# A change to a kernel

A Trainium2 kernel in raw Bass. Each change is traced through the code before it is run; then its result is given, and at the end why.

## The inputs

From the reference program:

~~~python
kernel_name = 'mk_conv_preact_d1_conv_nchw256_r4_664ca6'
_drawn_inputs = setup_inputs
def setup_inputs(seed: int=0):
    np.random.seed(seed)
    _w = jnp.asarray
    def _rec_inputs():
        import jax
        import jax.numpy as jnp
        _gk = jax.random.key(seed)
        x = -0.0003929 + 0.9999 * jax.random.normal(jax.random.fold_in(_gk, 1), (16, 64, 16, 16), jnp.float32)
        return x
    x = _rec_inputs()
    def _L0_conv_setup():
        import jax, jax.numpy as jnp
        import numpy as np
        HEADS = 8
        DIM_HEAD = 16
        DIM = 64
        HIDDEN = HEADS * DIM_HEAD
        EPS = 1e-05
        def group_norm(x, w, b, groups, eps=EPS):
            B, C, H, W = x.shape
            xg = x.reshape(B, groups, C // groups, H, W)
            mu = xg.mean(axis=(2, 3, 4), keepdims=True)
            var = xg.var(axis=(2, 3, 4), keepdims=True)
            xg = (xg - mu) * jax.lax.rsqrt(var + eps)
            x = xg.reshape(B, C, H, W)
            return x * w[None, :, None, None] + b[None, :, None, None]
        key = jax.random.key(seed)
        ks = jax.random.split(key, 4)
        B, H, W = (16, 16, 16)
        x = jax.random.normal(ks[0], (B, DIM, H, W), dtype=jnp.float32)
        qkv_w = jax.random.normal(ks[1], (3 * HIDDEN, DIM), dtype=jnp.float32) * 0.02
        qkv_b = jnp.zeros((3 * HIDDEN,), dtype=jnp.float32)
        out_w = jax.random.normal(ks[2], (DIM, HIDDEN), dtype=jnp.float32) * 0.02
        out_b = jnp.zeros((DIM,), dtype=jnp.float32)
        gn1_w = jnp.ones((DIM,), dtype=jnp.float32)
        gn1_b = jnp.zeros((DIM,), dtype=jnp.float32)
        gn2_w = jnp.ones((DIM,), dtype=jnp.float32)
        gn2_b = jnp.zeros((DIM,), dtype=jnp.float32)
        return {'x': x, 'gn1_w': gn1_w, 'gn1_b': gn1_b, 'qkv_w': qkv_w, 'qkv_b': qkv_b, 'out_w': out_w, 'out_b': out_b, 'gn2_w': gn2_w, 'gn2_b': gn2_b}
    _L0_conv_all = _L0_conv_setup()
    _L0_conv_in = {k: v for k, v in _L0_conv_all.items() if k in ('gn1_w', 'gn1_b', 'qkv_w', 'qkv_b', 'out_w', 'out_b', 'gn2_w', 'gn2_b')}
    del _L0_conv_all
    return {'x': x, 'L0_conv_gn1_w': _L0_conv_in['gn1_w'], 'L0_conv_gn1_b': _L0_conv_in['gn1_b'], 'L0_conv_qkv_w': _L0_conv_in['qkv_w'], 'L0_conv_qkv_b': _L0_conv_in['qkv_b'], 'L0_conv_out_w': _L0_conv_in['out_w'], 'L0_conv_out_b': _L0_conv_in['out_b'], 'L0_conv_gn2_w': _L0_conv_in['gn2_w'], 'L0_conv_gn2_b': _L0_conv_in['gn2_b']}
def setup_inputs(seed=0):
    import zlib
    import numpy as np
    out = dict(_drawn_inputs(seed))
    spreads = {'L0_conv_gn1_w': (1.0, 0.6),
     'L0_conv_gn1_b': (0.0, 0.507),
     'L0_conv_qkv_b': (0.0, 0.1),
     'L0_conv_out_b': (0.0, 0.1),
     'L0_conv_gn2_w': (1.0, 0.2),
     'L0_conv_gn2_b': (0.0, 0.1)}
    factors = {'L0_conv_qkv_w': 3.233}
    for name, (base, spread) in spreads.items():
        noise = np.random.default_rng([zlib.crc32(name.encode()), seed]).standard_normal(out[name].shape)
        drawn = base * np.exp(spread * noise) if base else spread * noise
        out[name] = jnp.asarray(drawn.astype(out[name].dtype))
    for name, factor in factors.items():
        out[name] = (out[name] * factor).astype(out[name].dtype)
    return out
~~~

## The kernel

This version passes the check below.

~~~python
import numpy as np
import concourse.bass as bass
import concourse.mybir as mybir
from contextlib import ExitStack
F32 = mybir.dt.float32
F32R = mybir.dt.float32r
ALU = mybir.AluOpType
ACT = mybir.ActivationFunctionType
AX = mybir.AxisListType
IMAGES, CHANNELS, SIDE = 16, 64, 16
PIX = SIDE * SIDE
HEADS, DIM = 8, 16
HIDDEN = HEADS * DIM
PAIRS = IMAGES // 2
P = 2 * CHANNELS
CHUNKS = PIX // 128
BLOCKS = 2 * CHUNKS
GROUPS = 32
GROUP_CH = CHANNELS // GROUPS
EPS = 1e-5
QSCALE = DIM ** -0.5
GROUPED = ((0, 1), (1, 3), (3, 5), (5, 8))
GN_STEPS = 6
DMA = 16
GN1_W, GN1_B, OUT_B, GN2_W, GN2_B, LOW_ROW, PARAMS = range(7)
CENTER, AVG_IMAGE, HEAD_MASK, MATRICES = range(4)
Q, KV = slice(0, HIDDEN), slice(HIDDEN, 3 * HIDDEN)
FOLDS = CHANNELS + 1
IMAGE_SIZE = CHANNELS * PIX
WARM = (5, 6, 2, 2, 4)
def attention_kernel(nc, x, params, weights, b_qkv, matrices, out):
    ctx = ExitStack()
    with ctx:
        def sb(name, shape, dt=F32):
            return ctx.enter_context(nc.sbuf_tensor(name, shape, dt))
        def sem(name):
            return ctx.enter_context(nc.semaphore(name))
        def bank(name, shape):
            return ctx.enter_context(nc.psum_tensor(name, shape, F32))
        x_sb = sb("x_sb", [P, PAIRS, PIX])
        par_avg = sb("par_avg", [P, PARAMS + P])
        par, avg_group = par_avg[:, 0:PARAMS], par_avg[:, PARAMS:PARAMS + P]
        mats = sb("mats", [P, MATRICES, P])
        w_all = sb("w_all", [P, 3 * HIDDEN + FOLDS])
        w_f, wo_sb = w_all[:, 0:3 * HIDDEN], w_all[:, 3 * HIDDEN:]
        brow = sb("brow", [P, 3 * HIDDEN])
        bhigh = sb("bhigh", [P, 3 * HIDDEN], F32R)
        bsplit = sb("bsplit", [P, 3 * HIDDEN], F32R)
        ones = sb("ones", [P, 512], F32R)
        scales = sb("scales", [P, 512], F32R)
        xstat = sb("xstat", [P, PAIRS, 6])
        xmv = sb("xmv", [P, PAIRS, 2])
        dev = sb("dev", [P, PAIRS])
        dev2 = sb("dev2", [P, PAIRS])
        gvar = sb("gvar", [P, PAIRS])
        pow_in = sb("pow_in", [P, PAIRS, 2])
        rstd = sb("rstd", [P, PAIRS, 2])
        minus_half = sb("minus_half", [P, 2 * PAIRS])
        coef_a = sb("coef_a", [P, PAIRS])
        mean_a = sb("mean_a", [P, PAIRS])
        coef_b = sb("coef_b", [P, PAIRS])
        coef_p = sb("coef_p", [P, PAIRS])
        mean_r = sb("mean_r", [P, PAIRS])
        rest0 = sb("rest0", [P, PAIRS])
        xn = sb("xn", [P, 2, PIX])
        kmx = sb("kmx", [128, BLOCKS * HEADS])
        ek = sb("ek", [128, 2, BLOCKS * HIDDEN])
        tree = sb("tree", [128, BLOCKS * HEADS, 8])
        tree2 = sb("tree2", [128, BLOCKS * HEADS, 4])
        tree3 = sb("tree3", [128, BLOCKS * HEADS, 2])
        ks = sb("ks", [128, 2, BLOCKS * HEADS])
        rks = sb("rks", [128, BLOCKS * HEADS])
        vs = sb("vs", [128, 2, BLOCKS * HIDDEN])
        nqmax = sb("nqmax", [HIDDEN, 2, 2])
        eq = sb("eq", [HIDDEN, 2, 2, PIX])
        qs = sb("qs", [HIDDEN, 2, 2])
        rq = sb("rq", [HIDDEN, 2, 2])
        ctxm = sb("ctxm", [HIDDEN, 2, HIDDEN])
        fold = sb("fold", [HIDDEN, 2, 2, FOLDS])
        obc = sb("obc", [P, 1])
        nb = sb("nb", [P, 2])
        oc = sb("oc", [P, 2, PIX])
        osq = sb("osq", [P, PIX])
        ssq = sb("ssq", [P, 2])
        ve = sb("ve", [P, 2])
        orstd = sb("orstd", [P, 2])
        coef_o = sb("coef_o", [P, 2])
        skip = sb("skip", [P, PAIRS, PIX])
        res = sb("res", [P, PAIRS, PIX])
        kv_ps = [bank(f"kv_ps{u}", [128, 2, CHUNKS, 2, HEADS, DIM]) for u in range(2)]
        q_ps = bank("q_ps", [128, 2, 2, PIX])
        o_ps = [bank(f"o_ps{u}", [128, 512]) for u in range(2)]
        MEAN, VAR = PIX, PIX + 1
        gavg_banks = (o_ps[0], o_ps[1]) * 2
        x_in = [sem(f"x_in{n}") for n in range(len(GROUPED))]
        par_in, mats_in, w_in, b_in = (sem(n) for n in ("par_in", "mats_in", "w_in", "b_in"))
        b_zero, ones_ready = sem("b_zero"), sem("ones_ready")
        w_ready, bhigh_ready, b_ready = sem("w_ready"), sem("bhigh_ready"), sem("b_ready")
        wsum_step, wsum_ready = sem("wsum_step"), sem("wsum_ready")
        obc_done, obc_ready = sem("obc_done"), sem("obc_ready")
        xstat_ready, xmv_ready, gavg_done = sem("xstat_ready"), sem("xmv_ready"), sem("gavg_done")
        gn_step, pow_ready, rstd_ready = sem("gn_step"), sem("pow_ready"), sem("rstd_ready")
        coef_ready, xn_ready = sem("coef_ready"), sem("xn_ready")
        kv_done = [sem(f"kv_done{n}") for n in range(2)]
        q_done = [sem(f"q_done{n}") for n in range(2)]
        kmax_ready, ksub_ready, kexp_ready = sem("kmax_ready"), sem("ksub_ready"), sem("kexp_ready")
        tree_step = sem("tree_step")
        ksum_ready, rks_ready, vs_ready = sem("ksum_ready"), sem("rks_ready"), sem("vs_ready")
        qmax_ready, qexp_ready, rq_ready = sem("qmax_ready"), sem("qexp_ready"), sem("rq_ready")
        ctx_done, ctxm_ready, fold_done, fold_ready = (
            sem("ctx_done"), sem("ctxm_ready"), sem("fold_done"), sem("fold_ready"))
        out_done, nb_ready = sem("out_done"), sem("nb_ready")
        ssq_ready, oc_ready, var_done = sem("ssq_ready"), sem("oc_ready"), sem("var_done")
        ve_ready, gn2_ready, coef_o_ready = sem("ve_ready"), sem("gn2_ready"), sem("coef_o_ready")
        skip_ready, res_ready = sem("skip_ready"), sem("res_ready")
        stored = sem("stored")
        def rows(image):
            return slice(image * CHANNELS, (image + 1) * CHANNELS)
        def folded(image):
            return slice(image * FOLDS, (image + 1) * FOLDS)
        def context_of(r):
            return o_ps[r][:, PIX:PIX + 2 * HIDDEN].rearrange("p (i d) -> p i d", i=2)
        def there(p):
            return 0 <= p < PAIRS
        def wait(eng, semaphore, value):
            if value > 0:
                eng.wait_ge(semaphore, value)
        def group_of(p):
            return next(g for g, (a, b) in enumerate(GROUPED) if p < b)
        def of(tensor, p):
            return tensor[:, p:p + 1]
        block = ctx.enter_context(nc.Block())
        @block.sync
        def _(sp):
            x_pair = x.rearrange("(p b) c n -> p (b c) n", b=2)
            o_pair = out.rearrange("(p b) c n -> p (b c) n", b=2)
            for n, (a, b) in enumerate(GROUPED):
                sp.dma_start(x_sb[:, a:b, :], x_pair[a:b].rearrange("p c n -> c p n")).then_inc(x_in[n], DMA)
            for p in range(PAIRS):
                sp.wait_ge(res_ready, p + 1)
                sp.dma_start(o_pair[p], res[:, p, :]).then_inc(stored, DMA)
            sp.wait_ge(stored, DMA * PAIRS)
        @block.gpsimd
        def _(pool):
            nc.gpsimd.memset(brow[:], 0.0).then_inc(b_zero, 1)
            nc.gpsimd.memset(minus_half[:], -0.5)
            nc.gpsimd.memset(ones[:].bitcast(F32), 1.0).then_inc(ones_ready, 1)
            nc.gpsimd.memset(scales[:].bitcast(F32), QSCALE).then_inc(ones_ready, 1)
            def group_rstd(g):
                a, b = GROUPED[g]
                pool.wait_ge(pow_ready, g + 1)
                nc.gpsimd.tensor_tensor(
                    rstd[:, a:b, :], pow_in[:, a:b, :],
                    minus_half[:, 2 * a:2 * b].rearrange("p (a t) -> p a t", t=2),
                    ALU.pow).then_inc(rstd_ready, 1)
            def key_sums(p):
                if not 0 <= p < PAIRS - 1:
                    return
                r = p % 2
                pool.wait_ge(kexp_ready, p + 1)
                wait(pool, tree_step, 3 * p)
                e = ek[:, r, :].rearrange("p (g d) -> p g d", d=DIM)
                nc.gpsimd.tensor_tensor(tree[:], e[:, :, 0:8], e[:, :, 8:16], ALU.add).then_inc(tree_step, 1)
                pool.wait_ge(tree_step, 3 * p + 1)
                nc.gpsimd.tensor_tensor(tree2[:], tree[:, :, 0:4], tree[:, :, 4:8],
                                        ALU.add).then_inc(tree_step, 1)
                pool.wait_ge(tree_step, 3 * p + 2)
                wait(pool, ksum_ready, p)
                nc.gpsimd.tensor_tensor(tree3[:], tree2[:, :, 0:2], tree2[:, :, 2:4],
                                        ALU.add).then_inc(tree_step, 1)
                pool.wait_ge(tree_step, 3 * p + 3)
                wait(pool, rks_ready, p - 1)
                nc.gpsimd.tensor_tensor(ks[:, r, :], tree3[:, :, 0], tree3[:, :, 1],
                                        ALU.add).then_inc(ksum_ready, 1)
            def gn2_scale(p):
                if not there(p):
                    return
                r = p % 2
                pool.wait_ge(ve_ready, p + 1)
                wait(pool, coef_o_ready, p - 1)
                nc.gpsimd.tensor_tensor(orstd[:, r:r + 1], ve[:, r:r + 1], minus_half[:, 0:1],
                                        ALU.pow).then_inc(gn2_ready, 1)
            def residual(p):
                if not there(p):
                    return
                pool.wait_ge(coef_ready, group_of(p) + 1)
                nc.gpsimd.tensor_scalar(skip[:, p, :], x_sb[:, p, :], of(coef_p, p), of(rest0, p),
                                        ALU.mult, ALU.add).then_inc(skip_ready, 1)
            pool.wait_ge(par_in, DMA)
            group_rstd(0)
            group_rstd(1)
            group_rstd(2)
            key_sums(0)
            group_rstd(3)
            for i in range(1, PAIRS):
                gn2_scale(i - 3)
                residual(i - 1)
                key_sums(i)
            gn2_scale(PAIRS - 3)
            residual(PAIRS - 1)
            gn2_scale(PAIRS - 2)
            gn2_scale(PAIRS - 1)
        @block.scalar
        def _(act):
            act.dma_start(par_avg[:], params).then_inc(par_in, DMA)
            act.dma_start(w_all[:, 0:3 * HIDDEN + CHANNELS], weights).then_inc(w_in, DMA)
            act.wait_ge(b_zero, 1)
            act.dma_start(brow[0:97:32, :], b_qkv).then_inc(b_in, DMA)
            act.dma_start(mats[:], matrices).then_inc(mats_in, DMA)
            act.preload_act_table(ACT.Exp)
            def bias_high():
                act.wait_ge(b_in, DMA)
                nc.scalar.activation(bhigh[:], brow[:], ACT.Copy).then_inc(bhigh_ready, 1)
            def affine(p):
                if not there(p):
                    return
                act.wait_ge(coef_ready, group_of(p) + 1)
                for image in range(2):
                    wait(act, kv_done[image], p - 1)
                    wait(act, q_done[image], p - 1)
                nc.scalar.activation(xn[:, p % 2, :], x_sb[:, p, :], ACT.Identity, bias=of(coef_b, p),
                                     scale=of(coef_a, p)).then_inc(xn_ready, 1)
            def key_exp(p):
                if not there(p):
                    return
                r = p % 2
                act.wait_ge(ksub_ready, p + 1)
                nc.scalar.activation(ek[:, r, :], ek[:, r, :], ACT.Exp).then_inc(kexp_ready, 1)
            def query_exp(p):
                if not there(p):
                    return
                r = p % 2
                act.wait_ge(qmax_ready, p + 1)
                wait(act, out_done, p - 1)
                wait(act, rq_ready, p - 1)
                for image in range(2):
                    last = nc.scalar.activation(eq[:, r, image, :], q_ps[:, image, 0, :], ACT.Exp,
                                                bias=nqmax[:, r, image:image + 1],
                                                accum_out=qs[:, r, image:image + 1])
                last.then_inc(qexp_ready, 1)
            def fold_copy(p):
                if not there(p):
                    return
                r = p % 2
                act.wait_ge(fold_done, p + 1)
                act.wait_ge(rq_ready, p + 1)
                wait(act, out_done, p - 1)
                for image in range(2):
                    last = nc.scalar.activation(fold[:, r, image, :], o_ps[r][:, folded(image)],
                                                ACT.Copy, scale=rq[:, r, image:image + 1])
                last.then_inc(fold_ready, 1)
            def squares(p):
                if not there(p):
                    return
                r = p % 2
                act.wait_ge(out_done, p + 1)
                act.wait_ge(nb_ready, p + 1)
                wait(act, var_done, p - 1)
                nc.scalar.activation(osq[:], o_ps[r][:, 0:PIX], ACT.Square, bias=of(nb, r),
                                     accum_out=of(ssq, r)).then_inc(ssq_ready, 1)
            def centred(p):
                if not there(p):
                    return
                r = p % 2
                wait(act, res_ready, p - 1)
                nc.scalar.activation(oc[:, r, :], o_ps[r][:, 0:PIX], ACT.Identity,
                                     bias=of(nb, r)).then_inc(oc_ready, 1)
            affine(0)
            bias_high()
            affine(1)
            key_exp(0)
            query_exp(0)
            for i in range(1, PAIRS):
                fold_copy(i - 2)
                affine(i + 1)
                squares(i - 2)
                centred(i - 2)
                key_exp(i)
                query_exp(i)
            fold_copy(PAIRS - 2)
            squares(PAIRS - 2)
            centred(PAIRS - 2)
            fold_copy(PAIRS - 1)
            squares(PAIRS - 1)
            centred(PAIRS - 1)
        @block.tensor
        def _(pe):
            def warm_up(count, to):
                for n in range(count):
                    nc.tensor.matmul(to, ones[:, 0:128], ones[:], start=True, stop=True,
                                     skip_group_check=True)
            def group_average(g):
                a, b = GROUPED[g]
                pe.wait_ge(xmv_ready, g + 1)
                wait(pe, coef_ready, g - 1)
                nc.tensor.matmul(gavg_banks[g][:, 0:2 * (b - a)], avg_group,
                                 xmv[:, a:b, :], start=True, stop=True).then_inc(gavg_done, 1)
            def keys_values(p):
                if not there(p):
                    return
                r = p % 2
                pe.wait_ge(xn_ready, p + 1)
                wait(pe, vs_ready, p - 1)
                for image in range(2):
                    nc.tensor.matmul(kv_ps[r][:, image, :, :, :, :], ones[rows(image), 0:128],
                                     bsplit[rows(image), KV].unsqueeze(1).broadcast_to(
                                         [CHANNELS, CHUNKS, 2 * HIDDEN]),
                                     start=True, stop=False, skip_group_check=True)
                for chunk in range(CHUNKS):
                    for image in range(2):
                        ins = nc.tensor.matmul(kv_ps[r][:, image, chunk, :, :, :],
                                               xn[rows(image), r, chunk * 128:(chunk + 1) * 128],
                                               w_f[rows(image), KV], start=False, stop=(chunk == CHUNKS - 1),
                                               skip_group_check=True)
                        if chunk == CHUNKS - 1:
                            ins.then_inc(kv_done[image], 1)
            def queries(p):
                if not there(p):
                    return
                r = p % 2
                wait(pe, qexp_ready, p)
                for image in range(2):
                    nc.tensor.matmul(q_ps[:, image, 0, :], bsplit[rows(image), Q], scales[rows(image), 0:PIX],
                                     start=True, stop=False, skip_group_check=True)
                for image in range(2):
                    nc.tensor.matmul(q_ps[:, image, 0, :], w_f[rows(image), Q], xn[rows(image), r, :],
                                     start=False, stop=True, skip_group_check=True).then_inc(q_done[image], 1)
            def context(p):
                if not there(p):
                    return
                r = p % 2
                pe.wait_ge(vs_ready, p + 1)
                wait(pe, oc_ready, p - 1)
                for blk in range(BLOCKS):
                    image, chunk = divmod(blk, CHUNKS)
                    cols = slice(blk * HIDDEN, (blk + 1) * HIDDEN)
                    ins = nc.tensor.matmul(context_of(r)[:, image, :], vs[:, r, cols], ek[:, r, cols],
                                           start=(blk == 0), stop=(chunk == CHUNKS - 1), skip_group_check=True)
                ins.then_inc(ctx_done, 1)
            def folds(p):
                if not there(p):
                    return
                pe.wait_ge(ctxm_ready, p + 1)
                for image in range(2):
                    ins = nc.tensor.matmul(o_ps[p % 2][:, folded(image)], ctxm[:, image, :], wo_sb,
                                           start=(image == 0), stop=True, skip_group_check=True)
                ins.then_inc(fold_done, 1)
            def means(p):
                if not there(p):
                    return
                r = p % 2
                pe.wait_ge(fold_ready, p + 1)
                for image in range(2):
                    nc.tensor.matmul(o_ps[r][rows(image), MEAN:MEAN + 1],
                                           qs[:, r, image:image + 1].broadcast_to([HIDDEN, CHANNELS]),
                                           fold[:, r, image, CHANNELS:FOLDS], start=True, stop=True,
                                           skip_group_check=True)
            def outputs(p):
                if not there(p):
                    return
                r = p % 2
                pe.wait_ge(fold_ready, p + 1)
                pe.wait_ge(qexp_ready, p + 1)
                for image in range(2):
                    ins = nc.tensor.matmul(o_ps[r][rows(image), 0:PIX], fold[:, r, image, 0:CHANNELS],
                                           eq[:, r, image, :], start=True, stop=True, skip_group_check=True)
                ins.then_inc(out_done, 1)
            def variance(p):
                if not there(p):
                    return
                r = p % 2
                pe.wait_ge(ssq_ready, p + 1)
                pe.wait_ge(oc_ready, p + 1)
                nc.tensor.matmul(o_ps[r][:, VAR:VAR + 1], mats[:, AVG_IMAGE, :], of(ssq, r),
                                 start=True, stop=True, skip_group_check=True).then_inc(var_done, 1)
            early = kv_ps[1][:, 0, :, :, :, :]
            pe.wait_ge(ones_ready, 2)
            warm_up(WARM[0], early)
            pe.wait_ge(par_in, DMA)
            group_average(0)
            warm_up(WARM[1], early)
            group_average(1)
            pe.wait_ge(w_ready, 1)
            pe.wait_ge(b_ready, 1)
            keys_values(0)
            queries(0)
            group_average(2)
            warm_up(WARM[2], early)
            keys_values(1)
            group_average(3)
            pe.wait_ge(mats_in, DMA)
            pe.wait_ge(coef_ready, 3)
            nc.tensor.matmul(o_ps[0][:, 0:1], mats[:, CENTER, :], par[:, OUT_B:OUT_B + 1],
                             start=True, stop=True).then_inc(obc_done, 1)
            queries(1)
            pe.wait_ge(obc_ready, 1)
            warm_up(WARM[4], o_ps[0][:])
            pe.wait_ge(coef_ready, len(GROUPED))
            pe.wait_ge(wsum_ready, 1)
            for i in range(1, PAIRS):
                means(i - 2)
                outputs(i - 2)
                context(i - 1)
                variance(i - 2)
                keys_values(i + 1)
                folds(i - 1)
                queries(i + 1)
            means(PAIRS - 2)
            outputs(PAIRS - 2)
            context(PAIRS - 1)
            variance(PAIRS - 2)
            folds(PAIRS - 1)
            means(PAIRS - 1)
            outputs(PAIRS - 1)
            variance(PAIRS - 1)
        @block.vector
        def _(dve):
            def raw_stats(g):
                a, b = GROUPED[g]
                dve.wait_ge(x_in[g], DMA)
                for p in range(a, b):
                    nc.vector.bn_stats(xstat[:, p, :], x_sb[:, p, :]).then_inc(xstat_ready, 1)
            def channel_moments(g):
                a, b = GROUPED[g]
                for p in range(a, b):
                    dve.wait_ge(xstat_ready, p + 1)
                    ins = nc.vector.bn_aggr(xmv[:, p, :], xstat[:, p, :])
                ins.then_inc(xmv_ready, 1)
            def averages_of(g):
                a, b = GROUPED[g]
                return gavg_banks[g][:, 0:2 * (b - a)].rearrange("p (a t) -> p a t", t=2)
            def group_variance(g):
                a, b = GROUPED[g]
                avg, s = averages_of(g), GN_STEPS * g
                dve.wait_ge(gavg_done, g + 1)
                nc.vector.tensor_tensor(dev[:, a:b], xmv[:, a:b, 0], avg[:, :, 0],
                                        ALU.subtract).then_inc(gn_step, 1)
                dve.wait_ge(gn_step, s + 1)
                nc.vector.tensor_tensor(dev2[:, a:b], dev[:, a:b], dev[:, a:b], ALU.mult).then_inc(gn_step, 1)
                dve.wait_ge(gn_step, s + 2)
                nc.vector.tensor_tensor(gvar[:, a:b], dev2[:, a:b], avg[:, :, 1], ALU.add).then_inc(gn_step, 1)
                dve.wait_ge(gn_step, s + 3)
                nc.vector.tensor_scalar(pow_in[:, a:b, 0], gvar[:, a:b], EPS, None, ALU.add)
                nc.vector.tensor_scalar(pow_in[:, a:b, 1], gvar[:, a:b], 1.0 + EPS, EPS * EPS,
                                        ALU.mult, ALU.add).then_inc(pow_ready, 1)
            def group_coefficients(g):
                a, b = GROUPED[g]
                avg, s = averages_of(g), GN_STEPS * g
                dve.wait_ge(rstd_ready, g + 1)
                dve.wait_ge(par_in, DMA)
                nc.vector.tensor_scalar(coef_a[:, a:b], rstd[:, a:b, 1], par[:, GN1_W:GN1_W + 1], None,
                                        ALU.mult).then_inc(gn_step, 1)
                nc.vector.tensor_scalar(coef_p[:, a:b], rstd[:, a:b, 0], 1.0, None, ALU.add)
                nc.vector.tensor_tensor(mean_r[:, a:b], rstd[:, a:b, 0], avg[:, :, 0],
                                        ALU.mult).then_inc(gn_step, 1)
                dve.wait_ge(gn_step, s + 5)
                nc.vector.tensor_tensor(mean_a[:, a:b], coef_a[:, a:b], avg[:, :, 0],
                                        ALU.mult).then_inc(gn_step, 1)
                nc.vector.tensor_scalar(rest0[:, a:b], mean_r[:, a:b], -1.0, par[:, GN2_B:GN2_B + 1],
                                        ALU.mult, ALU.add)
                dve.wait_ge(gn_step, s + 6)
                nc.vector.tensor_scalar(coef_b[:, a:b], mean_a[:, a:b], -1.0, par[:, GN1_B:GN1_B + 1],
                                        ALU.mult, ALU.add).then_inc(coef_ready, 1)
            def prepare_weights():
                dve.wait_ge(w_in, DMA)
                nc.vector.tensor_scalar(w_f[:, Q], w_f[:, Q], QSCALE, None, ALU.mult).then_inc(w_ready, 1)
            def sum_output_weights():
                nc.vector.tensor_reduce(wo_sb[:, CHANNELS:FOLDS], wo_sb[:, 0:CHANNELS], AX.X,
                                        ALU.add).then_inc(wsum_step, 1)
            def mean_output_weights():
                dve.wait_ge(wsum_step, 1)
                nc.vector.tensor_scalar(wo_sb[:, CHANNELS:FOLDS], wo_sb[:, CHANNELS:FOLDS], 1.0 / IMAGE_SIZE,
                                        None, ALU.mult).then_inc(wsum_ready, 1)
            def prepare_bias():
                dve.wait_ge(bhigh_ready, 1)
                nc.vector.scalar_tensor_tensor(out=bsplit[:], in0=bhigh[:].bitcast(F32),
                                               scalar=par[:, LOW_ROW:LOW_ROW + 1], in1=brow[:],
                                               op0=ALU.mult, op1=ALU.add).then_inc(b_ready, 1)
            def spread(t):
                return t.rearrange("p (b g) -> p b g", b=BLOCKS).unsqueeze(3).broadcast_to(
                    [128, BLOCKS, HEADS, DIM])
            def per_head(t):
                return t.rearrange("p (b g d) -> p b g d", b=BLOCKS, g=HEADS)
            def half_of(p, n):
                return kv_ps[p % 2][:].rearrange("p i c t g d -> p (i c) t g d")[:, :, n, :, :]
            def key_max(p):
                if not there(p):
                    return
                for image in range(2):
                    dve.wait_ge(kv_done[image], p + 1)
                wait(dve, ksub_ready, p)
                nc.vector.tensor_reduce(kmx[:], half_of(p, 0), AX.X, ALU.max).then_inc(kmax_ready, 1)
            def key_shift(p):
                if not there(p):
                    return
                r = p % 2
                dve.wait_ge(kmax_ready, p + 1)
                wait(dve, ctx_done, p - 1)
                nc.vector.tensor_tensor(per_head(ek[:, r, :]), half_of(p, 0), spread(kmx[:]),
                                        ALU.subtract).then_inc(ksub_ready, 1)
            def query_max(p):
                if not there(p):
                    return
                for image in range(2):
                    dve.wait_ge(q_done[image], p + 1)
                wait(dve, qexp_ready, p - 1)
                nc.vector.tensor_reduce(nqmax[:, p % 2, :], q_ps[:, :, 0, :], AX.X, ALU.max,
                                        negate=True).then_inc(qmax_ready, 1)
            def key_norm(p):
                if not there(p):
                    return
                dve.wait_ge(ksum_ready, p + 1)
                wait(dve, vs_ready, p)
                nc.vector.reciprocal(rks[:], ks[:, p % 2, :]).then_inc(rks_ready, 1)
            def last_key_sums():
                p = PAIRS - 1
                dve.wait_ge(kexp_ready, p + 1)
                dve.wait_ge(rks_ready, p - 1)
                nc.vector.tensor_reduce(ks[:, p % 2, :], ek[:, p % 2, :].rearrange("p (g d) -> p g d", d=DIM),
                                        AX.X, ALU.add).then_inc(ksum_ready, 1)
            def scale_values(p):
                if not there(p):
                    return
                r = p % 2
                dve.wait_ge(rks_ready, p + 1)
                wait(dve, ctx_done, p - 1)
                nc.vector.tensor_tensor(per_head(vs[:, r, :]), half_of(p, 1), spread(rks[:]),
                                        ALU.mult).then_inc(vs_ready, 1)
            def mask_context(p):
                if not there(p):
                    return
                r = p % 2
                dve.wait_ge(qexp_ready, p + 1)
                wait(dve, fold_ready, p - 1)
                nc.vector.reciprocal(rq[:, r, :], qs[:, r, :]).then_inc(rq_ready, 1)
                dve.wait_ge(ctx_done, p + 1)
                wait(dve, fold_done, p)
                nc.vector.tensor_tensor(ctxm[:], context_of(r),
                                        mats[:, HEAD_MASK, :].unsqueeze(1).broadcast_to([P, 2, HIDDEN]),
                                        ALU.mult).then_inc(ctxm_ready, 1)
            def output_bias():
                dve.wait_ge(obc_done, 1)
                nc.vector.tensor_copy(obc[:], o_ps[0][:, 0:1]).then_inc(obc_ready, 1)
            def minus_mean(p):
                if not there(p):
                    return
                r = p % 2
                wait(dve, obc_ready, 1)
                dve.wait_ge(out_done, p + 1)
                wait(dve, oc_ready, p - 1)
                nc.vector.tensor_tensor(of(nb, r), obc[:], o_ps[r][:, MEAN:MEAN + 1],
                                        ALU.subtract).then_inc(nb_ready, 1)
            def variance_eps(p):
                if not there(p):
                    return
                r = p % 2
                dve.wait_ge(var_done, p + 1)
                wait(dve, gn2_ready, p - 1)
                nc.vector.tensor_scalar(of(ve, r), o_ps[r][:, VAR:VAR + 1], 1.0 / PIX, EPS, ALU.mult,
                                        ALU.add).then_inc(ve_ready, 1)
            def output_scale(p):
                if not there(p):
                    return
                r = p % 2
                dve.wait_ge(gn2_ready, p + 1)
                nc.vector.tensor_scalar(of(coef_o, r), of(orstd, r), par[:, GN2_W:GN2_W + 1], None,
                                        ALU.mult).then_inc(coef_o_ready, 1)
            def finish(p):
                if not there(p):
                    return
                r = p % 2
                dve.wait_ge(coef_o_ready, p + 1)
                dve.wait_ge(oc_ready, p + 1)
                dve.wait_ge(skip_ready, p + 1)
                nc.vector.scalar_tensor_tensor(out=res[:, p, :], in0=oc[:, r, :], scalar=of(coef_o, r),
                                               in1=skip[:, p, :], op0=ALU.mult,
                                               op1=ALU.add).then_inc(res_ready, 1)
            raw_stats(0)
            channel_moments(0)
            group_variance(0)
            prepare_weights()
            raw_stats(1)
            channel_moments(1)
            group_coefficients(0)
            group_variance(1)
            prepare_bias()
            group_coefficients(1)
            raw_stats(2)
            channel_moments(2)
            key_max(0)
            group_variance(2)
            key_shift(0)
            query_max(0)
            group_coefficients(2)
            raw_stats(3)
            channel_moments(3)
            key_max(1)
            output_bias()
            key_norm(0)
            group_variance(3)
            scale_values(0)
            key_shift(1)
            query_max(1)
            sum_output_weights()
            group_coefficients(3)
            mean_output_weights()
            mask_context(0)
            for i in range(2, PAIRS - 1):
                key_max(i)
                key_norm(i - 1)
                scale_values(i - 1)
                minus_mean(i - 2)
                key_shift(i)
                query_max(i)
                variance_eps(i - 2)
                output_scale(i - 3)
                mask_context(i - 1)
                finish(i - 3)
            key_max(PAIRS - 1)
            key_norm(PAIRS - 2)
            scale_values(PAIRS - 2)
            minus_mean(PAIRS - 3)
            key_shift(PAIRS - 1)
            query_max(PAIRS - 1)
            variance_eps(PAIRS - 3)
            mask_context(PAIRS - 2)
            last_key_sums()
            output_scale(PAIRS - 4)
            key_norm(PAIRS - 1)
            scale_values(PAIRS - 1)
            minus_mean(PAIRS - 2)
            finish(PAIRS - 4)
            output_scale(PAIRS - 3)
            mask_context(PAIRS - 1)
            finish(PAIRS - 3)
            variance_eps(PAIRS - 2)
            minus_mean(PAIRS - 1)
            output_scale(PAIRS - 2)
            finish(PAIRS - 2)
            variance_eps(PAIRS - 1)
            output_scale(PAIRS - 1)
            finish(PAIRS - 1)
def kernel(**inputs):
    import concourse.bacc as bacc
    from concourse.bass_utils import run_bass_kernel_spmd
    arr = {k: np.ascontiguousarray(v) for k, v in inputs.items()}
    c = np.arange(P)
    names = ("gn1_w", "gn1_b", "out_b", "gn2_w", "gn2_b")
    low_row = np.where(c % 64 < 32, 0.0, -1.0).astype(np.float32)
    params = np.stack([np.concatenate([arr["L0_conv_" + n]] * 2) for n in names] + [low_row], axis=1)
    group = (c[:, None] // GROUP_CH == c[None, :] // GROUP_CH) / GROUP_CH
    image = (c[:, None] // CHANNELS == c[None, :] // CHANNELS) / CHANNELS
    heads = c[:, None] // DIM == c[None, :] // DIM
    matrices = np.stack([np.eye(P) - image, image, heads], axis=1).astype(np.float32)
    data = {
        "x": arr["x"].reshape(IMAGES, CHANNELS, PIX),
        "params": np.concatenate([params, group.astype(np.float32)], axis=1),
        "weights": np.concatenate([np.concatenate([arr["L0_conv_qkv_w"].T] * 2), arr["L0_conv_out_w"].T], axis=1),
        "b_qkv": np.stack([arr["L0_conv_qkv_b"]] * 4),
        "matrices": matrices,
    }
    nc = bacc.Bacc("TRN2", target_bir_lowering=False, num_devices=1)
    args = [nc.dram_tensor(n + "_dram", a.shape, mybir.dt.from_np(a.dtype), kind="ExternalInput").ap()
            for n, a in data.items()]
    out = nc.dram_tensor("out_dram", (IMAGES, CHANNELS, PIX), F32, kind="ExternalOutput").ap()
    attention_kernel(nc, *args, out)
    r = run_bass_kernel_spmd(nc, [{n + "_dram": a for n, a in data.items()}], core_ids=[0])
    return r.results[0]["out_dram"].reshape(IMAGES, CHANNELS, SIDE, SIDE)
~~~

## The check

Each version is built for the chip and then run in the instruction-level simulator with its race detector on. The run must end, and the outputs must be finite and agree with the reference within bounds. A version can fail by a data race, a semaphore race, a deadlock, NaN or inf, wrong values, a read of memory that it has not written, or a refusal by the build. The simulator fills memory that was never written with NaN and refuses most reads of bytes that still belong to an earlier tile.

## Change 1, to the kernel above

~~~diff
--- before.py
+++ after.py
@@ -193,11 +193,11 @@
             key_sums(0)
             group_rstd(3)
             for i in range(1, PAIRS):
+                residual(i - 1)
                 gn2_scale(i - 3)
-                residual(i - 1)
                 key_sums(i)
+            residual(PAIRS - 1)
             gn2_scale(PAIRS - 3)
-            residual(PAIRS - 1)
             gn2_scale(PAIRS - 2)
             gn2_scale(PAIRS - 1)
         @block.scalar
@@ -271,12 +271,12 @@
             key_exp(0)
             query_exp(0)
             for i in range(1, PAIRS):
+                affine(i + 1)
+                key_exp(i)
                 fold_copy(i - 2)
-                affine(i + 1)
+                query_exp(i)
                 squares(i - 2)
                 centred(i - 2)
-                key_exp(i)
-                query_exp(i)
             fold_copy(PAIRS - 2)
             squares(PAIRS - 2)
             centred(PAIRS - 2)
@@ -392,19 +392,19 @@
             pe.wait_ge(coef_ready, 3)
             nc.tensor.matmul(o_ps[0][:, 0:1], mats[:, CENTER, :], par[:, OUT_B:OUT_B + 1],
                              start=True, stop=True).then_inc(obc_done, 1)
-            queries(1)
             pe.wait_ge(obc_ready, 1)
             warm_up(WARM[4], o_ps[0][:])
             pe.wait_ge(coef_ready, len(GROUPED))
             pe.wait_ge(wsum_ready, 1)
             for i in range(1, PAIRS):
+                queries(i)
+                folds(i - 2)
                 means(i - 2)
                 outputs(i - 2)
+                keys_values(i + 1)
                 context(i - 1)
                 variance(i - 2)
-                keys_values(i + 1)
-                folds(i - 1)
-                queries(i + 1)
+            folds(PAIRS - 2)
             means(PAIRS - 2)
             outputs(PAIRS - 2)
             context(PAIRS - 1)
@@ -596,40 +596,31 @@
             channel_moments(3)
             key_max(1)
             output_bias()
+            key_shift(1)
             key_norm(0)
             group_variance(3)
             scale_values(0)
-            key_shift(1)
             query_max(1)
             sum_output_weights()
             group_coefficients(3)
             mean_output_weights()
-            mask_context(0)
-            for i in range(2, PAIRS - 1):
+            for i in range(2, PAIRS):
                 key_max(i)
+                mask_context(i - 2)
+                key_shift(i)
                 key_norm(i - 1)
+                variance_eps(i - 3)
                 scale_values(i - 1)
+                query_max(i)
                 minus_mean(i - 2)
-                key_shift(i)
-                query_max(i)
-                variance_eps(i - 2)
                 output_scale(i - 3)
-                mask_context(i - 1)
                 finish(i - 3)
-            key_max(PAIRS - 1)
-            key_norm(PAIRS - 2)
-            scale_values(PAIRS - 2)
-            minus_mean(PAIRS - 3)
-            key_shift(PAIRS - 1)
-            query_max(PAIRS - 1)
-            variance_eps(PAIRS - 3)
             mask_context(PAIRS - 2)
             last_key_sums()
-            output_scale(PAIRS - 4)
+            variance_eps(PAIRS - 3)
             key_norm(PAIRS - 1)
             scale_values(PAIRS - 1)
             minus_mean(PAIRS - 2)
-            finish(PAIRS - 4)
             output_scale(PAIRS - 3)
             mask_context(PAIRS - 1)
             finish(PAIRS - 3)
~~~

### Trace

1. The diff, hunk by hunk.
 - Pool: `residual(i - 1)` moves ahead of `gn2_scale(i - 3)`, and the tail is reordered the same way (`skip`, `orstd`, semaphores `skip_ready`, `gn2_ready`).
 - Scalar: the loop becomes affine(i+1), key_exp(i), fold_copy(i-2), query_exp(i), squares(i-2), centred(i-2) (`xn`, `ek`, `fold`, `eq`, `osq`, `oc`).
 - Tensor: `queries(1)` ahead of the loop is removed. The loop becomes queries(i), folds(i-2), means(i-2), outputs(i-2), keys_values(i+1), context(i-1), variance(i-2), with `folds(PAIRS - 2)` after it (`q_ps`, `o_ps`, `kv_ps`, `q_done`, `fold_done`).
 - Vector: `key_shift(1)` moves earlier, `mask_context(0)` goes into the loop as mask_context(i-2), variance_eps becomes i-3, the loop runs to i = 7, and the tail shrinks.

2. Pool hunk. `residual(p)` waits `coef_ready >= group_of(p) + 1` and writes its own `skip[:, p, :]`. At i=1 it is residual(0), needing coef_ready 1. At i=5, residual(4) needs 3. At i=6, residual(5) has group 3 and needs 4. Could residual now block a gn2_scale that the Vector queue needs first? coef_ready 4 comes from group_coefficients(3), ahead of the Vector loop, so in steady state it does not. key_sums(i) feeds key_norm(i) one Vector trip later, and gn2_scale(i-3) needs variance_eps(i-3), at Vector trip i. No cycle in this hunk.

3. Scalar hunk, middle trip i=4. affine(5) waits kv_done 4 and q_done 4: keys_values(3) is in PE trip 2 and queries(3) in PE trip 3. key_exp(4) waits ksub_ready 5 from key_shift(4). fold_copy(2) waits fold_done 3, from folds(2) in PE trip 4, and rq_ready 3 from mask_context(2) in Vector trip 4. query_exp(4) waits out_done 3, from outputs(2) in PE trip 4, which needs only fold_ready 3. Each producer sits ahead of its consumer.

4. Tensor loop, the same trip. queries(4) waits qexp_ready 4, from query_exp(3) in Scalar trip 3. Its `xn` slot 0 was waited for by keys_values(4) in PE trip 3, which precedes it on this queue. folds(2) waits ctxm_ready 3; mask_context(2) needs ctx_done 3, from context(2) in PE trip 3. context(3) waits vs_ready 4 and oc_ready 2.

5. Does context(3) overwrite `VAR` (column 257 of `o_ps[1]`) before variance_eps(1) has read it? variance_eps(i-3) = variance_eps(1) stands ahead of scale_values(3) on the Vector queue at trip 4, and context(3) waits for scale_values(3). The Trainium skill's PSUM page states that the Vector queue is strict FIFO, and the VectorE page that the next op normally starts after the pipe of the former has emptied. The placement ahead of scale_values serves that reuse.

6. Accumulation bits: between the four context matmuls of one pair no other matmul goes to that bank, because folds, means, outputs and variance of pair i-2 use the other `o_ps`. The first context matmul has `start=(blk == 0)`, so image 1's first matmul finds clear bits and overwrites.

7. Last trips. Vector i=7 runs key_max(7), mask_context(5), key_shift(7), key_norm(6), variance_eps(4), scale_values(6), query_max(7), minus_mean(5), output_scale(4), finish(4). The tail supplies mask_context 6 and 7, variance_eps 5 to 7, output_scale 5 to 7, minus_mean 6 and 7, and finish 5 to 7. Every index occurs once. On PE, queries run 0 to 7: 0 ahead of the loop, 1 to 7 inside it.

8. The start of the loop is where `queries(1)` left. What does the Vector queue need around there? PE, after the change:
 `nc.tensor.matmul(o_ps[0][:, 0:1], ...)`, then `pe.wait_ge(obc_ready, 1)`, warm_up, `pe.wait_ge(coef_ready, len(GROUPED))`, `pe.wait_ge(wsum_ready, 1)`, then trip i=1 with queries(1).
 `len(GROUPED)` is 4. So queries(1) is issued only after coef_ready has reached 4 and wsum_ready 1.

9. Who raises coef_ready to 4? Only `group_coefficients(g)` increments it, once per group. group_coefficients(0) to (2) give 3; the fourth is group_coefficients(3). The Vector order ahead of it is: key_max(1), output_bias(), key_shift(1), key_norm(0), group_variance(3), scale_values(0), query_max(1), sum_output_weights(), group_coefficients(3).

10. `query_max(1)` has `dve.wait_ge(q_done[image], p + 1)`, that is q_done 2 for both images. q_done is incremented only by the second matmul of `queries(p)`, once per call and image. With queries(0) alone issued, each q_done stands at 1.

11. Could another queue break this? Everything ahead of query_max(1) can finish. key_max(1) needs kv_done 2, from keys_values(1), issued before the PE wait. output_bias needs obc_done, and that matmul needs coef_ready 3, which exists. key_norm(0) needs ksum_ready 1 from key_sums(0). group_variance(3) needs gavg_done 4, from group_average(3), also ahead of the PE wait; it needs xmv_ready 4 from channel_moments(3), earlier on the Vector queue. So the Vector engine reaches query_max(1) and stops at q_done 1 < 2.

12. PE passes obc_ready 1, runs the warm-up matmuls into `o_ps[0]`, and stops at coef_ready 3 < 4. Vector waits for queries(1), which lies behind the PE wait; PE waits for group_coefficients(3), which lies behind the Vector wait. Neither the Pool nor the Scalar engine increments q_done or coef_ready. In the version before, `queries(1)` stood ahead of the coef_ready 4 wait, and that wait sits in no helper that moved with it. A raised wsum_ready would not help either, since PE stops at the coef_ready wait ahead of it; and mean_output_weights also lies behind query_max(1).

13. Remaining engines at that point: Scalar trip 1 reaches affine(2), which needs q_done 1 and kv_done 1, then key_exp(1), then query_exp(1) blocked on qmax_ready 2. Pool completes residual(0) and key_sums(1), and later stalls at residual(5) on coef_ready 4 or earlier. The sync queue waits on res_ready 1. All queues stand still.

14. Weighing. The steady-state reordering holds, VAR reuse included. The hang at start-up is independent of timing: Vector at `q_done >= 2`, PE at `coef_ready >= 4`, each behind the other. No wrong read or race was found ahead of it. The forecast is a deadlock before any store.

Verdict before the run: it deadlocks (chance of passing: 3 in 100).

### Result

The version deadlocked.

~~~text
DeadlockException: Deadlock detected!
simulate(): machine quiescent with 9 timeline(s) still parked — deadlock:
  Core 0: DVE waits for PE, PE waits for DVE.
  Core 0: DVE is stuck at I-794 (EventSemaphore, just before kernel.py:507): q_done0 (Sem127) is 1 and must be >= 2. PE I-443 (Matmult, kernel.py:326) would add 1, but comes 3 instructions after I-440, where PE is stuck; 6 more instructions would add to it.
  Core 0: PE is stuck at I-440 (EventSemaphore, just before kernel.py:323): coef_ready (Sem123) is 3 and must be >= 4. DVE I-806 (TensorScalarPtr, kernel.py:462) would add 1, but comes 9 instructions after I-794, where DVE is stuck.
  Core 0: ACT is stuck at I-227 (Activation, kernel.py:237): qmax_ready (Sem136) is 1 and must be >= 2. DVE I-795 (TensorReduce, kernel.py:507) would add 1, but comes 1 instruction after I-794, where DVE is stuck; 6 more instructions would add to it.
  Core 0: SP is stuck at I-57 (DMACopy, kernel.py:141): res_ready (Sem152) is 0 and must be >= 1. DVE I-864 (TensorScalarPtr, kernel.py:575) would add 1, but comes 42 instructions after I-794, where DVE is stuck; 7 more instructions would add to it.
  Core 0: PL is stuck at I-111 (EventSemaphore, just before kernel.py:163): kexp_ready (Sem131) is 2 and must be >= 3. ACT I-236 (Activation, kernel.py:228) would add 1, but comes 5 instructions after I-227, where ACT is stuck; 5 more instructions would add to it.
~~~

## Trying a fix

Steps 8 to 12 found this fault. DVE I-794 is the `q_done[0]` wait of `query_max(1)`, standing at 1 of 2; PE I-440 is the `coef_ready` wait, standing at 3 of 4. A repair must issue `queries(1)` before that wait.

~~~diff
--- before.py
+++ after.py
@@ -395,8 +395,9 @@
             pe.wait_ge(obc_ready, 1)
             warm_up(WARM[4], o_ps[0][:])
-            pe.wait_ge(coef_ready, len(GROUPED))
-            pe.wait_ge(wsum_ready, 1)
             for i in range(1, PAIRS):
                 queries(i)
+                if i == 1:
+                    pe.wait_ge(coef_ready, len(GROUPED))
+                    pe.wait_ge(wsum_ready, 1)
                 folds(i - 2)
                 means(i - 2)
~~~

`queries(1)` now needs only `qexp_ready` 1 and the `xn` slot already awaited by `keys_values(1)`, so `query_max(1)` and `group_coefficients(3)` can run. Both guards still precede every fold and the first context write to `o_ps[1]`. The risk is a race the hang hid, chiefly `VAR` reuse, which rests on in-order reads by the Vector engine. Each later wait and the tail trace to an earlier producer, and that outweighs the risk. Chance of passing: 91 in 100.

The patched version passed the check.

The run confirms that the start-up cycle is gone and that this order hid no second fault the check sees; it was not run on a chip. The patch cures the fault and keeps the reordered loop. "A repair must issue `queries(1)` before that wait" is false: `group_coefficients(3)` and both output-weight steps could precede `query_max(1)`. "needs only" omits the `obc_ready` wait ahead of the warm-up. `keys_values(2)` and `context(0)` still stand behind both guards.

## Why change 1 failed

The rule comes from the code and the message: two queues stop for good when each stands at a wait and the increments that this wait still lacks lie behind the wait at which the other stands. Before the change, `queries(1)` stood ahead of the PE's `coef_ready` and `wsum_ready` waits, so the order on the Vector queue closed no cycle. A chip would hang too: the Trainium skill's page on debugging hangs names an unsatisfiable set of semaphore waits as a usual cause.

The trace in hindsight. Steps 8 to 12 decided it, and the message confirms the values they derived. Step 3 is false in a side remark: outputs(2) "needs only fold_ready 3". The code also has `pe.wait_ge(qexp_ready, p + 1)`, that is 3, raised by query_exp(2). Step 13 left Pool's stop open ("residual(5) on coef_ready 4 or earlier"). The message settles it at kexp_ready 2 against 3, the wait in key_sums(2), so residual(1) also got past. Its Scalar and sync stalls are confirmed. The steady-state findings of steps 2 to 7 were not run in the failing version, since PE stopped ahead of its first loop trip and Vector ahead of its loop; the patched version ran the same order of calls in the loop and passed.

To carry over. When a call that raises a semaphore moves past a wait on its own queue, list what the other queue must pass before it satisfies that wait, and check every wait left in between, here obc_ready and wsum_ready as well as coef_ready.
